# A change to a kernel

A Trainium2 kernel in Tile for eight cores. Each change is traced through the code before it is run; then its result is given, and at the end why.

## The inputs

From the reference program:

~~~python
kernel_name = 'mk_seq_postln_d1_jaxref_r2_72dee5'
_drawn_inputs = setup_float32
def setup_float32(seed: int=0):
    np.random.seed(seed)
    _w = jnp.asarray
    def _L0_attn_setup():
        import jax, jax.numpy as jnp
        import numpy as np
        D_MODEL = 512
        NUM_HEADS = 16
        B, S = (1, 2048)
        key = jax.random.key(0)
        kx, kq, kk, kv, ko = jax.random.split(key, 5)
        std = (1.0 / D_MODEL) ** 0.5
        def trunc(k):
            return std * jax.random.truncated_normal(k, -3.0, 3.0, (D_MODEL, D_MODEL), dtype=jnp.float32)
        return {'x': jax.random.normal(kx, (B, S, D_MODEL), dtype=jnp.float32), 'W_Q': trunc(kq), 'W_K': trunc(kk), 'W_V': trunc(kv), 'W_O': trunc(ko)}
    _L0_attn_in = _L0_attn_setup()
    def _L0_ffn_setup():
        import jax, jax.numpy as jnp
        import numpy as np
        B, S, D, E = (2, 1024, 512, 8)
        key = jax.random.key(0)
        ks = jax.random.split(key, 5)
        x = jax.random.normal(ks[0], (B, S, D), dtype=jnp.float32)
        router_w = jax.random.normal(ks[1], (E, D), dtype=jnp.float32) * 0.02
        router_b = jnp.zeros((E,), dtype=jnp.float32)
        expert_w = jax.random.normal(ks[2], (E, D, D), dtype=jnp.float32) * 0.02
        expert_b = jnp.zeros((E, D), dtype=jnp.float32)
        return {'x': x, 'router_w': router_w, 'router_b': router_b, 'expert_w': expert_w, 'expert_b': expert_b}
    _L0_ffn_in = _L0_ffn_setup()
    _d = {'L0_attn_x': _L0_attn_in['x'], 'L0_attn_W_Q': _L0_attn_in['W_Q'], 'L0_attn_W_K': _L0_attn_in['W_K'], 'L0_attn_W_V': _L0_attn_in['W_V'], 'L0_attn_W_O': _L0_attn_in['W_O'], 'L0_ffn_router_w': _L0_ffn_in['router_w'], 'L0_ffn_router_b': _L0_ffn_in['router_b'], 'L0_ffn_expert_w': _L0_ffn_in['expert_w'], 'L0_ffn_expert_b': _L0_ffn_in['expert_b']}
    _x0 = _d['L0_attn_x']
    _d['L0_attn_x'] = jax.random.normal(jax.random.fold_in(jax.random.key(0), 1), (8, 1024, 512), dtype=_x0.dtype)
    del _x0
    return _d
def setup_float32(seed=0):
    import zlib
    import numpy as np
    out = dict(_drawn_inputs(seed))
    spreads = {'L0_ffn_router_b': (0.0, 0.1), 'L0_ffn_expert_b': (0.0, 0.347)}
    factors = {}
    for name, (base, spread) in spreads.items():
        noise = np.random.default_rng([zlib.crc32(name.encode()), seed]).standard_normal(out[name].shape)
        drawn = base * np.exp(spread * noise) if base else spread * noise
        out[name] = jnp.asarray(drawn.astype(out[name].dtype))
    for name, factor in factors.items():
        out[name] = (out[name] * factor).astype(out[name].dtype)
    return out
def setup_inputs():
    return {k: jnp.asarray(v).astype(jnp.bfloat16) for k, v in setup_float32(0).items()}
~~~

## The kernel

This version passes the check below.

~~~python
from collections import deque
from contextlib import ExitStack
from concourse import mybir
import concourse.bass as bass
from concourse.libnrt import ArmIdentity
from concourse.replica_groups import get_dma_mask_from_physical
ALL = ("core_a", "core_b", "hbm")
def input_shard_spec():
    return {
        "L0_ffn_expert_w": (ALL, None, None),
    }
GROUPS = [(0, 1, 2, 3), (4, 5)]
GOF = {t: g for g, ts in enumerate(GROUPS) for t in ts}
NGS = [len(ts) + 7 for ts in GROUPS]
NG = max(NGS)
PER = [1.3, 1.3, 1.3, 1.7, 1.8]
FLAG = 6
LO, HI = 1e-15, 1e15
BLOCKS = [(0, 256), (256, 256), (512, 256), (768, 128), (896, 128)]
BY_LOGICAL = {a.logical: a for a in (ArmIdentity(k, n=128) for k in range(128))}
def mask_to_0(arm, r):
    base = arm.logical - arm.logical % 8
    return get_dma_mask_from_physical(int(BY_LOGICAL[base + r]), int(BY_LOGICAL[base]))
def kernel(tc, ins, outs):
    nc = tc.nc
    bf = mybir.dt.bfloat16
    f32 = mybir.dt.float32
    ACT = mybir.ActivationFunctionType
    ALU = mybir.AluOpType
    AX = mybir.AxisListType
    out = outs[0]
    x = ins["L0_attn_x"]
    W = [ins["L0_attn_W_" + c] for c in "QKVO"]
    rw, rb = ins["L0_ffn_router_w"], ins["L0_ffn_router_b"]
    ew, eb = ins["L0_ffn_expert_w"], ins["L0_ffn_expert_b"]
    NT = 8
    groups = [list(range(8))]
    with ExitStack() as st:
        cst = st.enter_context(tc.sbuf_pool(name="cst", bufs=1))
        wk = st.enter_context(tc.sbuf_pool(name="wk", bufs=2))
        pp = st.enter_context(tc.sbuf_pool(name="pp", bufs=3))
        ps_s = st.enter_context(tc.psum_pool(name="ps_s", bufs=5))
        ps_m = st.enter_context(tc.psum_pool(name="ps_m", bufs=3))
        dr = st.enter_context(tc.tile_pool(name="dr", bufs=1, space=bass.MemoryType.DRAM))
        ident = cst.tile([128, 128], bf, name="ident")
        ones = cst.tile([128, 128], bf, name="ones")
        desc = cst.tile([128, 8], f32, name="desc")
        mhalf = cst.tile([128, 1], f32, name="mhalf")
        i32 = mybir.dt.int32
        trii = cst.tile([128, 128], bf, name="trii")
        tri = cst.tile([128, 128], bf, name="tri")
        thr = cst.tile([128, 8, 4], f32, name="thr")
        low = cst.tile([128, 8, 8], f32, name="low")
        tix = cst.tile([128, NG, 8], f32, name="tix")
        ohall = cst.tile([128, NT, 8], bf, name="ohall")
        wall = cst.tile([128, NT], f32, name="wall")
        ohpad = cst.tile([128, 2, 128], bf, name="ohpad")
        ebp = cst.tile([128, 512], bf, name="ebp")
        rbb = cst.tile([128, 8], bf, name="rbb")
        xn = cst.tile([128, NT, 512], bf, name="xn")
        wn = cst.tile([128, 4, 4, 512], bf, name="wn")
        en = cst.tile([128, 4, 512], bf, name="en")
        xv = x.rearrange("b (t p) d -> p b t d", p=128)
        def wv(i):
            return W[i].rearrange("(t p) d -> p t d", p=128)
        nc.scalar.dma_start(out=wn[:, 0], in_=wv(0))
        nc.scalar.dma_start(out=wn[:, 2], in_=wv(2))
        for arm in tc.SwitchCoreId([mybir.EngineType.SP], n=128):
            mine = xv[:, arm.logical % 8]
            nc.sync.dma_start(out=xn[:, 0:2], in_=mine[:, 0:2])
            nc.sync.dma_start(out=wn[:, 1], in_=wv(1))
            nc.sync.dma_start(out=xn[:, 2:NT], in_=mine[:, 2:NT])
        nc.sync.dma_start(out=wn[:, 3], in_=wv(3))
        nc.sync.dma_start(out=en[:], in_=ew[0].rearrange("(t p) d -> p t d", p=128))
        rwn = cst.tile([8, 512], bf, name="rwn")
        nc.sync.dma_start(out=rwn[:], in_=rw[:, :])
        nc.vector.memset(ebp[:], 0.0)
        nc.sync.dma_start(out=ebp[0:8, :], in_=eb[:, :])
        nc.sync.dma_start(out=rbb[:], in_=rb[:].unsqueeze(0).to_broadcast([128, 8]))
        zer = cst.tile([128, 512], bf, name="zer")
        nc.vector.memset(zer[:], 0.0)
        nc.vector.memset(ones[:], 1.0)
        nc.vector.memset(mhalf[:], -0.5)
        nc.gpsimd.affine_select(out=ident[:], in_=ones[:], pattern=[[-1, 128]], compare_op=ALU.is_equal, fill=0.0, base=0, channel_multiplier=1)
        nc.vector.memset(ohpad[:], 0.0)
        nc.gpsimd.affine_select(out=tri[:], in_=ones[:], pattern=[[1, 128]], compare_op=ALU.is_gt, fill=0.0, base=0, channel_multiplier=-1)
        nc.gpsimd.affine_select(out=trii[:], in_=ones[:], pattern=[[1, 128]], compare_op=ALU.is_ge, fill=0.0, base=0, channel_multiplier=-1)
        nc.vector.memset(low[:], 1.0)
        nc.gpsimd.affine_select(out=low[:], in_=low[:], pattern=[[1, 8], [-1, 8]], compare_op=ALU.is_gt, fill=0.0, base=0, channel_multiplier=0)
        nc.gpsimd.iota(thr[:], pattern=[[0, 8], [128, 4]], base=0, channel_multiplier=0, allow_small_or_imprecise_dtypes=True)
        nc.gpsimd.iota(tix[:], pattern=[[1, NG], [0, 8]], base=0, channel_multiplier=0, allow_small_or_imprecise_dtypes=True)
        nc.gpsimd.iota(desc[:], pattern=[[-1, 8]], base=8, channel_multiplier=0, allow_small_or_imprecise_dtypes=True)
        xT = cst.tile([128, 4, 1024], bf, name="xT")
        wT = cst.tile([128, 4, 4, 512], bf, name="wT")
        eT = cst.tile([128, 4, 512], bf, name="eT")
        eTall = cst.tile([128, 8, 2048], bf, name="eTall")
        rwT = cst.tile([128, 4, 8], bf, name="rwT")
        QK = cst.tile([128, 4, 2, 1024], bf, name="QK")
        V = cst.tile([128, NT, 16, 33], bf, name="V")
        nc.vector.memset(V[:, :, :, 32:33], 1.0)
        rcall = cst.tile([128, NT, 16], f32, name="rcall")
        x1 = cst.tile([128, NT, 512], bf, name="x1")
        gat = [dr.tile([8, 128, 512], bf, name=f"gat{t}")[:].rearrange("r p f -> p r f") for t in range(3)]
        gat += [wn[:, 0:2].rearrange("p a b f -> p (a b) f"), wn[:, 2:4].rearrange("p a b f -> p (a b) f")]
        gat += [cst.tile([128, 8, 514 if t == FLAG else 512], bf, name=f"gat{t}")[:] for t in range(5, 8)]
        nc.vector.memset(gat[FLAG][:, :, 512:514], 0.0)
        xs = [dr.tile([n * 128, 512], bf, name=f"xs{g}") for g, n in enumerate(NGS)]
        ys = [dr.tile([n * 128, 512], bf, name=f"ys{g}") for g, n in enumerate(NGS)]
        xg0 = cst.tile([128, NGS[0], 512], bf, name="xg0")
        yg = xn
        sloti = cst.tile([128, NT], i32, name="sloti")
        tei = [cst.tile([128, n], i32, name=f"tei{g}") for g, n in enumerate(NGS)]
        evac = [0]
        def copy_alt(o, i):
            evac[0] += 1
            if evac[0] % 2:
                nc.vector.tensor_copy(o, i)
            else:
                nc.scalar.copy(o, i)
        def transpose4(dst, srcs, cp):
            p = ps_m.tile([128, 4, 128], bf, name="tp", tag="m")
            for j, s in enumerate(srcs):
                nc.tensor.transpose(p[:, j], s, ident[:])
            cp(dst, p[:])
        def do_xT(t, cp):
            transpose4(xT[:, :, t * 128:(t + 1) * 128], [xn[:, t, c * 128:(c + 1) * 128] for c in range(4)], cp)
        def do_wT(i, c, cp):
            transpose4(wT[:, i, c].rearrange("p (t o) -> p t o", t=4), [wn[:, i, t, c * 128:(c + 1) * 128] for t in range(4)], cp)
        def do_qk(hg, t0, n, cp):
            for i0 in range(0, n, 256):
                pq = ps_m.tile([128, 2, 256], f32, name="pq", tag="m")
                ts = slice(t0 + i0, t0 + i0 + 256)
                for i in range(2):
                    for c in range(4):
                        nc.tensor.matmul(pq[:, i], wT[:, i, c, hg * 128:(hg + 1) * 128], xT[:, c, ts], start=c == 0, stop=c == 3)
                cp(QK[:, hg, :, ts], pq[:])
        def do_v(t, cp):
            pv = ps_m.tile([128, 512], f32, name="pv", tag="m")
            for c in range(4):
                nc.tensor.matmul(pv[:], xT[:, c, t * 128:(t + 1) * 128], wT[:, 2, c], start=c == 0, stop=c == 3)
            cp(V[:, t, :, 0:32], pv[:].rearrange("p (h d) -> p h d", h=16))
        vcp = nc.vector.tensor_copy
        order = ExitStack()
        order.enter_context(tc.manual_schedule(engines={mybir.EngineType.PE, mybir.EngineType.SP, mybir.EngineType.Pool}))
        for t in range(2):
            do_xT(t, copy_alt)
        for i in range(2):
            for c in range(4):
                do_wT(i, c, copy_alt)
        for hg in range(4):
            do_qk(hg, 0, 256, vcp)
        for c in range(4):
            do_wT(2, c, copy_alt)
        for t in range(2):
            do_v(t, vcp)
        with tc.collective(replica_groups=groups, shared_outs=[eTall[:]] + gat, sems=NT + 1) as cc:
            def expert_bcast():
                inc = cc.remote_dma_broadcast_einops(eTall[:], eT[:].rearrange("p c o -> p (c o)"), remote_sem=cc.sems[NT], repeat="R p f -> S p R f")
                cc.wait_inc(cc.sems[NT], inc, acquire=[eTall[:]])
            def do_eT(c):
                transpose4(eT[:, c].rearrange("p (t o) -> p t o", t=4), [en[:, t, c * 128:(c + 1) * 128] for t in range(4)], vcp)
            def do_rwT():
                p = ps_m.tile([128, 4, 8], bf, name="tpr", tag="m")
                for c in range(4):
                    nc.tensor.transpose(p[:, c], rwn[:, c * 128:(c + 1) * 128], ident[0:8, 0:8])
                vcp(rwT[:], p[:])
            def layernorm(dst, h, on_act=False):
                st6 = wk.tile([128, 6], f32, name="st6")
                mv = wk.tile([128, 2], f32, name="mv")
                rs = wk.tile([128, 1], f32, name="rs")
                nc.vector.bn_stats(st6[:], h)
                nc.vector.bn_aggr(mv[:], st6[:])
                nc.vector.tensor_scalar_add(rs[:], mv[:, 1:2], 1e-5)
                nc.gpsimd.tensor_tensor(rs[:], rs[:], mhalf[:], op=ALU.pow)
                if on_act:
                    nb = wk.tile([128, 1], f32, name="nb")
                    nc.vector.scalar_tensor_tensor(nb[:], mv[:, 0:1], -1.0, rs[:], op0=ALU.mult, op1=ALU.mult)
                    nc.scalar.activation(dst, h, ACT.Identity, bias=nb[:], scale=rs[:])
                else:
                    nc.vector.tensor_scalar(dst, h, mv[:, 0:1], rs[:], op0=ALU.subtract, op1=ALU.mult)
            yns = {}
            state = {"tail": False}
            def post_yT(t):
                yT = wk.tile([128, 4, 128], bf, name="yT")
                transpose4(yT[:], [yns[t][:, c * 128:(c + 1) * 128] for c in range(4)], vcp)
                state[t] = dict(yT=yT)
            def post_o(t):
                yT = state[t]["yT"]
                po = ps_m.tile([128, 512], f32, name="po", tag="m")
                for c in range(4):
                    nc.tensor.matmul(po[:], yT[:, c], wT[:, 3, c], start=c == 0, stop=c == 3)
                h = wk.tile([128, 512], f32, name="h")
                nc.vector.tensor_add(h[:], po[:], xn[:, t])
                layernorm(x1[:, t], h[:])
            def post_x1T(t):
                x1T = wk.tile([128, 4, 128], bf, name="x1T", bufs=3)
                transpose4(x1T[:], [x1[:, t, c * 128:(c + 1) * 128] for c in range(4)], vcp)
                state[t]["x1T"] = x1T
            def post_router(t):
                x1T = state[t]["x1T"]
                pl = ps_m.tile([128, 8], f32, name="pl", tag="m")
                for c in range(4):
                    nc.tensor.matmul(pl[:], x1T[:, c], rwT[:, c], start=c == 0, stop=c == 3)
                lg = wk.tile([128, 8], f32, name="lg")
                lmax = wk.tile([128, 1], f32, name="lmax")
                nlm = wk.tile([128, 1], f32, name="nlm")
                ex = wk.tile([128, 8], f32, name="ex")
                sm = wk.tile([128, 1], f32, name="sm")
                oh = wk.tile([128, 8], f32, name="oh", bufs=3)
                m2 = wk.tile([128, 1], f32, name="m2")
                nc.vector.tensor_add(lg[:], pl[:], rbb[:])
                nc.vector.reduce_max(lmax[:], lg[:], axis=AX.X)
                nc.vector.tensor_scalar_mul(nlm[:], lmax[:], -1.0)
                nc.scalar.activation(ex[:], lg[:], ACT.Exp, bias=nlm[:], accum_out=sm[:])
                nc.vector.scalar_tensor_tensor(oh[:], lg[:], lmax[:], desc[:], op0=ALU.is_ge, op1=ALU.mult)
                nc.vector.reduce_max(m2[:], oh[:], axis=AX.X)
                if t in GOF:
                    nc.vector.tensor_scalar(ohall[:, t], oh[:], m2[:], None, op0=ALU.is_equal)
                else:
                    nc.vector.tensor_scalar(oh[:], oh[:], m2[:], None, op0=ALU.is_equal)
                nc.vector.reciprocal(wall[:, t:t + 1], sm[:])
                state[t].update(oh=oh)
            def post_ohT(t):
                op = ohpad[:, t % 2]
                nc.vector.tensor_copy(op[:, 0:8], ohall[:, t] if t in GOF else state[t]["oh"][:])
                pt = ps_m.tile([128, 128], bf, name="pt", tag="m")
                nc.tensor.transpose(pt[:], op, ident[:])
                ohT = wk.tile([128, 128], bf, name="ohT", bufs=8)
                vcp(ohT[:], pt[:])
                state[t]["ohT"] = ohT
            def post_bias(t, dense=False):
                ohT = state[t]["ohT"]
                pb = ps_s.tile([128, 512], f32, name="s") if state["tail"] else ps_m.tile([128, 512], f32, name="pb", tag="m")
                nc.tensor.matmul(pb[:], ohT[:], ebp[:], start=True, stop=dense or t not in GOF)
                if t in GOF and not dense:
                    nc.tensor.matmul(pb[:], ident[:], yg[:, t], start=False, stop=True)
                    state[t]["acc"] = pb
                else:
                    acc = wk.tile([128, 512], f32, name="acc", bufs=1)
                    vcp(acc[:], pb[:])
                    state[t]["acc"] = acc
            def post_expert(t, e):
                x1T, acc, oh = state[t]["x1T"], state[t]["acc"], state[t]["oh"]
                pe = ps_s.tile([128, 512], f32, name="s") if t == 7 else ps_m.tile([128, 512], f32, name="pe", tag="m")
                for c in range(4):
                    nc.tensor.matmul(pe[:], x1T[:, c], eTall[:, e, c * 512:(c + 1) * 512], start=c == 0, stop=c == 3)
                nc.vector.scalar_tensor_tensor(acc[:], pe[:], oh[:, e:e + 1], acc[:], op0=ALU.mult, op1=ALU.add)
            def unsafe_rows(ot):
                ok = wk.tile([128, 128], bf, name="ok", bufs=1)
                cn = wk.tile([128, 1], f32, name="cn", bufs=1)
                rc = rcall[:].rearrange("p t h -> p (t h)")
                nc.vector.tensor_scalar(ok[:], rc, LO, None, op0=ALU.is_ge)
                nc.vector.scalar_tensor_tensor(ok[:], rc, HI, ok[:], op0=ALU.is_le, op1=ALU.mult)
                nc.vector.tensor_reduce(cn[:], ok[:], axis=AX.X, op=ALU.add)
                nc.vector.tensor_scalar(ot[:, 512:514], cn[:].to_broadcast([128, 2]), -1.0, 128.0, op0=ALU.mult, op1=ALU.add)
            def any_unsafe():
                fs = wk.tile([128, 1], f32, name="fs", bufs=1)
                fb = wk.tile([128, 1], bf, name="fb", bufs=1)
                fi = wk.tile([128, 1], i32, name="fi", bufs=1)
                nc.vector.tensor_reduce(fs[:], gat[FLAG][:, 1:8, 512], axis=AX.X, op=ALU.add)
                nc.vector.tensor_add(fb[:], fs[:], state["ot", FLAG][:, 512:513])
                pf = ps_m.tile([128, 1], f32, name="pf", tag="m")
                nc.tensor.matmul(pf[:], ones[:], fb[:], start=True, stop=True)
                vcp(fi[:], pf[:])
                return nc.values_load(fi[0:1, 0:1], min_val=0, max_val=1 << 20, skip_runtime_bounds_check_because="a sum of at most 131072 counts")
            def safe_attention(t):
                yns[t] = wk.tile([128, 512], bf, name="yn", bufs=4)
                PT = xT[:, 0:1].rearrange("p a (k q) -> p (a k) q", q=128)
                n = (t + 1) * 128
                sc = float(32 ** -0.5)
                for h in range(16):
                    r, hg = h % 4 * 32, h // 4
                    mx = wk.tile([128, 2], f32, name="mx", bufs=1)
                    nb = wk.tile([128, 1], f32, name="nbs", bufs=1)
                    rc = wk.tile([128, 1], f32, name="rc", bufs=1)
                    P = pp.tile([128, 4, 512], bf, name="P")
                    hs = []
                    for i, c0 in enumerate(range(0, n, 512)):
                        w = min(512, n - c0)
                        s = ps_s.tile([128, 512], f32, name="s")
                        nc.tensor.matmul(s[:, 0:w], QK[r:r + 32, hg, 0, t * 128:t * 128 + 128], QK[r:r + 32, hg, 1, c0:c0 + w], start=True, stop=True, tile_position=(r, 0))
                        hh = wk.tile([128, 512], f32, name="h")
                        vcp(hh[:, 0:w], s[:, 0:w])
                        if c0 + w == n:
                            v = hh[:, w - 128:w]
                            nc.gpsimd.affine_select(out=v, in_=v, pattern=[[-1, 128]], compare_op=ALU.is_ge, fill=-3.0e38, base=0, channel_multiplier=1)
                        nc.vector.reduce_max(mx[:, i:i + 1], hh[:, 0:w], axis=AX.X)
                        hs.append((i, w, hh))
                    if len(hs) == 2:
                        nc.vector.tensor_tensor(mx[:, 0:1], mx[:, 0:1], mx[:, 1:2], op=ALU.max)
                    nc.vector.tensor_scalar_mul(nb[:], mx[:, 0:1], -sc)
                    for i, w, hh in hs:
                        nc.scalar.activation(P[:, i, 0:w], hh[:, 0:w], ACT.Exp, bias=nb[:], scale=sc)
                    for k0 in range(0, t + 1, 4):
                        m = min(4, t + 1 - k0)
                        p = ps_m.tile([128, 4, 128], bf, name="tp", tag="m")
                        for k in range(m):
                            nc.tensor.transpose(p[:, k], P[:, k0 // 4, k * 128:k * 128 + 128], ident[:])
                        vcp(PT[:, k0:k0 + m], p[:, 0:m])
                    y = ps_m.tile([128, 33], f32, name="y", tag="m")
                    for k in range(t + 1):
                        nc.tensor.matmul(y[:], PT[:, k], V[:, k, h], start=k == 0, stop=k == t)
                    nc.vector.reciprocal(rc[:], y[:, 32:33])
                    nc.vector.tensor_scalar(yns[t][:, h * 32:h * 32 + 32], y[:, 0:32], rc[:], None, op0=ALU.mult)
            def safe_path():
                with tc.For_i(0, 8) as b:
                    nc.sync.dma_start(out=xn[:], in_=xv[:, bass.ds(b, 1)].rearrange("p b t d -> p (b t) d"))
                    for t in range(NT):
                        do_xT(t, vcp)
                    for hg in range(4):
                        do_qk(hg, 0, 1024, vcp)
                    for t in range(NT):
                        do_v(t, vcp)
                    for t in range(NT):
                        safe_attention(t)
                        post_yT(t)
                        post_o(t)
                        post_x1T(t)
                        post_router(t)
                        if t in GOF:
                            vcp(state[t]["oh"][:], ohall[:, t])
                        post_ohT(t)
                        post_bias(t, True)
                        for e in range(8):
                            post_expert(t, e)
                        ot = wk.tile([128, 512], bf, name="ot", bufs=3)
                        h2 = wk.tile([128, 512], f32, name="h")
                        nc.vector.scalar_tensor_tensor(h2[:], state[t]["acc"][:], wall[:, t:t + 1], x1[:, t], op0=ALU.mult, op1=ALU.add)
                        layernorm(ot[:], h2[:])
                        nc.sync.dma_start(out=out[bass.ds(b, 1), t * 128:t * 128 + 128, :].rearrange("b p d -> (b p) d"), in_=ot[:])
            def post_final(t):
                if t == FLAG:
                    ot = cst.tile([128, 514], bf, name="otf")
                    unsafe_rows(ot)
                else:
                    ot = wk.tile([128, 512], bf, name="ot", bufs=3)
                text = ot[:, 0:512]
                h2 = wk.tile([128, 512], f32, name="h")
                nc.vector.scalar_tensor_tensor(h2[:], state[t]["acc"][:], wall[:, t:t + 1], x1[:, t], op0=ALU.mult, op1=ALU.add)
                layernorm(text, h2[:], state["tail"])
                for arm in tc.SwitchCoreId([mybir.EngineType.Pool], n=128):
                    r = arm.logical % 8
                    if r == 0:
                        cc.wait_inc(cc.sems[t], sum(mask_to_0(arm, k).bit_count() for k in range(1, 8)), acquire=[gat[t][:, 1:8]])
                    else:
                        to = BY_LOGICAL[arm.logical - r]
                        cc.remote_dma(gat[t][:, r], ot[:], remote_sem=cc.sems[t], pid=to.pa.pnc, routing_id=arm.pa.rid, dma_engine_mask=mask_to_0(arm, r))
                state["ot", t] = ot
            def post_store(t):
                for arm in tc.SwitchCoreId([mybir.EngineType.SP], n=128):
                    if arm.logical % 8 == 0:
                        nc.sync.dma_start(out=out[0, t * 128:t * 128 + 128, :], in_=state["ot", t][:, 0:512])
                        nc.sync.dma_start(out=out[1:8, t * 128:t * 128 + 128, :].rearrange("r p f -> p r f"), in_=gat[t][:, 1:8, 0:512])
            def dispatch(g):
                ts = GROUPS[g]
                n, ng = len(ts), NGS[g]
                a, b = ts[0], ts[-1] + 1
                cum = ps_m.tile([128, n + 1, 8], f32, name="cum", tag="m")
                for t in range(n + 1):
                    if t < n:
                        nc.tensor.matmul(cum[:, t], tri[:], ohall[:, a + t], start=t == 0, stop=True, skip_group_check=True)
                    for u in range(t):
                        nc.tensor.matmul(cum[:, t], ones[:], ohall[:, a + u], start=False, stop=t == n and u == n - 1, skip_group_check=True)
                cnt = wk.tile([128, 8, 4], f32, name="cnt", bufs=1)
                T = wk.tile([128, 8], f32, name="T", bufs=1)
                S8 = wk.tile([128, 8, 8], f32, name="S8", bufs=1)
                S = wk.tile([128, 8], f32, name="S", bufs=1)
                En = wk.tile([128, 8], f32, name="En", bufs=1)
                S128 = wk.tile([128, 8], f32, name="S128", bufs=1)
                sl = wk.tile([128, 4, 8], f32, name="sl", bufs=1)
                slot = wk.tile([128, 4], f32, name="slot", bufs=1)
                ti = wk.tile([128, NG, 8], f32, name="ti", bufs=1)
                te = wk.tile([128, NG], f32, name="te", bufs=1)
                nc.vector.tensor_tensor(cnt[:], cum[:, n].unsqueeze(2).to_broadcast([128, 8, 4]), thr[:], op=ALU.is_gt)
                nc.vector.tensor_reduce(T[:], cnt[:], axis=AX.X, op=ALU.add)
                nc.vector.tensor_tensor(S8[:], T[:].unsqueeze(1).to_broadcast([128, 8, 8]), low[:], op=ALU.mult)
                nc.vector.tensor_reduce(S[:], S8[:], axis=AX.X, op=ALU.add)
                nc.vector.tensor_scalar_mul(S128[:], S[:], 128.0)
                nc.vector.tensor_tensor(sl[:, 0:n], cum[:, 0:n], S128[:].unsqueeze(1).to_broadcast([128, n, 8]), op=ALU.add)
                nc.vector.tensor_tensor(sl[:, 0:n], sl[:, 0:n], ohall[:, a:b], op=ALU.mult)
                nc.vector.tensor_reduce(slot[:, 0:n], sl[:, 0:n], axis=AX.X, op=ALU.add)
                nc.vector.tensor_scalar_min(sloti[:, a:b], slot[:, 0:n], float(ng * 128 - 1))
                sc = []
                for t in ts:
                    i = nc.gpsimd.indirect_dma_start(out=xs[g][:, :], out_offset=bass.IndirectOffsetOnAxis(ap=sloti[:, t:t + 1], axis=0), in_=x1[:, t], in_offset=None)
                    for k in sc:
                        tc.declare_no_dep(i.ins, k.ins, reason="the scatters write distinct rows")
                    sc.append(i)
                state["sc", g] = sc
                nc.vector.tensor_add(En[:], S[:], T[:])
                nc.vector.tensor_tensor(ti[:, 0:ng], En[:].unsqueeze(1).to_broadcast([128, ng, 8]), tix[:, 0:ng], op=ALU.is_le)
                nc.vector.tensor_reduce(te[:, 0:ng], ti[:, 0:ng], axis=AX.X, op=ALU.add)
                nc.vector.tensor_scalar_min(te[:, 0:ng], te[:, 0:ng], 7.0)
                nc.vector.tensor_copy(tei[g][:], te[:, 0:ng])
            def gload(g):
                ng = NGS[g]
                parts = [(xg0[:, 0:2], 0, 2), (xg0[:, 2:6], 2, 6), (xg0[:, 6:ng], 6, ng)] if g == 0 else [(xT[:].rearrange("p a (b f) -> p (a b) f", f=512), 0, 8), (en[:], 8, ng)]
                for buf, a, b in parts:
                    ld = nc.sync.dma_start(out=buf[:, 0:b - a], in_=xs[g][a * 128:b * 128, :].rearrange("(i p) d -> p i d", p=128))
                    for k in state["sc", g]:
                        tc.add_manual_dep(ld.ins, k.ins.name, mybir.DependencyInfo(mybir.DependencyClass.Sync, mybir.DependencyReason.DATA), reason="reads the scattered rows")
                    for i in range(a, b):
                        state["xg", g, i] = buf[:, i - a]
            def greg(g, i):
                state["reg", g, i] = nc.values_load(
                    tei[g][0:1, i:i + 1], engines=(mybir.EngineType.PE,), min_val=0, max_val=7,
                    skip_runtime_bounds_check_because="a count of expert ends clamped to 7")
            def gx(g, i):
                xgT = wk.tile([128, 4, 128], bf, name="xgT", bufs=2)
                transpose4(xgT[:], [state["xg", g, i][:, c * 128:(c + 1) * 128] for c in range(4)], nc.scalar.copy if state["tail"] else vcp)
                state["g", g, i] = xgT
            def gm(g, i):
                xgT = state["g", g, i]
                r = state["reg", g, i]
                pe = ps_m.tile([128, 512], f32, name="pe", tag="m")
                for c in range(4):
                    nc.tensor.matmul(pe[:], xgT[:, c], eTall[:, bass.ds(r, 1), c * 512:(c + 1) * 512].rearrange("p a f -> p (a f)"), start=c == 0, stop=c == 3)
                ysb = wk.tile([128, 512], bf, name="ysb", bufs=8)
                nc.scalar.copy(ysb[:], pe[:])
                nc.gpsimd.dma_start(out=ys[g][i * 128:(i + 1) * 128, :], in_=ysb[:])
            def combine(g):
                for t in GROUPS[g]:
                    nc.gpsimd.indirect_dma_start(out=yg[:, t], out_offset=None, in_=ys[g][:, :], in_offset=bass.IndirectOffsetOnAxis(ap=sloti[:, t:t + 1], axis=0))
            def zero_xs():
                for g, n in enumerate(NGS):
                    nc.sync.dma_start(out=xs[g][:, :].rearrange("(i p) d -> p i d", p=128), in_=zer[:].unsqueeze(1).to_broadcast([128, n, 512]))
            def item(cost, f, *a):
                return cost, lambda: f(*a)
            done = set()
            def proj(f, *a):
                f(*a)
                done.add((f, *a[:2]))
            def l_proj(q0):
                t = q0 // 128
                return ([item(0.3, proj, do_xT, t, vcp), item(0.3, proj, do_xT, t + 1, vcp), item(1.05, proj, do_qk, 0, q0, 256, vcp),
                         item(1.05, proj, do_v, t, vcp), item(1.05, proj, do_v, t + 1, vcp)]
                        + [item(1.05, proj, do_qk, hg, q0, 256, copy_alt if q0 < 768 else vcp) for hg in range(1, 4)])
            def need(*key):
                while key not in done:
                    c, f = fill.popleft()
                    f()
                    clk[0] += c
            def chain_of(q0, nq, *end):
                ts = range(q0 // 128, (q0 + nq) // 128)
                return ([[item(0.3, post_yT, t) for t in ts], [item(1.05, post_o, t) for t in ts]] + ([[]] if nq > 128 else [])
                        + [[item(0.3, post_x1T, t) for t in ts], [item(0.2, post_router, t) for t in ts], [item(0.07, post_ohT, t) for t in ts] + list(end)])
            def l_group(g):
                r = [item(0.3, gx, g, 0)]
                for i in range(NGS[g]):
                    if i + 1 < NGS[g]:
                        r.append(item(0.3, gx, g, i + 1))
                    if i + 4 < NGS[g]:
                        r.append(item(0.1, greg, g, i + 4))
                    r.append(item(1.05, gm, g, i))
                return r
            def l_out(ts):
                r = []
                for t in ts:
                    r.append(item(0.35, post_bias, t))
                    if t not in GOF:
                        r += [item(1.05, post_expert, t, e) for e in range(8)]
                    r.append(item(0, post_final, t))
                    r.append(item(0, post_store, t))
                return r
            chain = deque()
            fill = deque()
            lazy = []
            clk = [0.0]
            def lazily(delay, items):
                lazy.extend((clk[0] + delay, c, f) for c, f in items)
            def consume(budget, stage=True):
                todo = deque(chain.popleft() if stage and chain else ())
                while todo or budget > 0:
                    late = next((v for v in lazy if v[0] <= clk[0]), None)
                    if todo:
                        c, f = todo.popleft()
                    elif fill:
                        c, f = fill.popleft()
                    elif late:
                        lazy.remove(late)
                        _, c, f = late
                    else:
                        return
                    f()
                    budget -= c
                    clk[0] += c
            def start(g):
                dispatch(g)
                gload(g)
                lazily(6, [item(0.1, greg, g, i) for i in range(4)])
                lazily(12, l_group(g) + [item(0, finish, g)])
            def finish(g):
                combine(g)
                lazy[0:0] = [(clk[0] + 7, c, f) for c, f in l_out(GROUPS[g])]
            def av(q0, nq, hg, yp, kts, Ps, last):
                nkt, nqt = (q0 + nq) // 128, nq // 128
                for kt in kts:
                    if kt > 1:
                        need(do_v, kt, vcp)
                for i, kt in enumerate(kts):
                    o0 = max(0, kt * 128 - q0)
                    for h in range(4):
                        for a in range(o0 // 128, nqt):
                            nc.tensor.matmul(yp[:, a, h], Ps[:, h, i * nq + a * 128 - o0:i * nq + a * 128 - o0 + 128], V[:, kt, hg * 4 + h],
                                             start=kt == 0 and h == 0 and a == 0, stop=kt == nkt - 1 or (a == 0 and nqt == 2 and kt == nkt - 2), skip_group_check=True)
                if last:
                    t0 = q0 // 128
                    rc = rcall[:, t0:t0 + nqt, hg * 4:hg * 4 + 4].unsqueeze(3)
                    nc.vector.reciprocal(rc, yp[:, :, :, 32:33])
                    for a in range(nqt):
                        nc.vector.tensor_tensor(yns[t0 + a][:, hg * 128:(hg + 1) * 128].rearrange("p (h d) -> p h d", h=4), yp[:, a, :, 0:32],
                                                rcall[:, t0 + a, hg * 4:hg * 4 + 4].unsqueeze(2).to_broadcast([128, 4, 32]), op=ALU.mult)
            fill.extend(l_proj(256) + [item(0, zero_xs)] + [item(0.3, do_wT, 3, c, vcp) for c in range(4)] + [item(0.3, do_rwT)])
            fill.extend(l_proj(512) + [item(0.3, do_eT, c) for c in range(4)] + [item(0, expert_bcast)] + l_proj(768))
            pend = None
            for bi, (q0, nq) in enumerate(BLOCKS):
                kpu = 512 // nq
                nkt = (q0 + nq) // 128
                nqt = nq // 128
                def after_first(b):
                    end = {1: [item(0.5, start, 0)], 2: [item(0.5, start, 1)]}
                    end.update({b: [item(0, lambda t=t: lazily(0, l_out((t,))))] for b, t in ((3, 6), (4, 7))})
                    stages = chain_of(*BLOCKS[b], *end.get(b, ()))
                    for i, v in enumerate(stages):
                        if i < len(chain):
                            chain[i] = chain[i] + v
                        else:
                            chain.append(v)
                per = PER[bi]
                for a in range(nqt):
                    yns[q0 // 128 + a] = wk.tile([128, 512], bf, name="yn", bufs=4)
                for hg in range(4):
                    yp = None
                    for k0 in range(0, nkt, kpu):
                        kts = list(range(k0, min(nkt, k0 + kpu)))
                        ss = []
                        if q0:
                            need(do_qk, hg, q0 // 256 * 256)
                        for h in range(4):
                            s = ps_s.tile([128, 512], f32, name="s")
                            ss.append(s)
                        n = 0
                        for i, kt in enumerate(kts):
                            o0 = max(0, kt * 128 - q0)
                            n = i * nq + nq - o0
                            for h in range(4):
                                r = h * 32
                                nc.tensor.matmul(ss[h][:, i * nq:n], QK[r:r + 32, hg, 1, kt * 128:(kt + 1) * 128],
                                                 QK[r:r + 32, hg, 0, q0 + o0:q0 + nq], start=True, stop=True, tile_position=(r, 0))
                        Ps = pp.tile([128, 4, 512], bf, name="P")
                        for h in range(4):
                            nc.scalar.activation(Ps[:, h, 0:n], ss[h][:, 0:n], ACT.Exp, scale=float(32 ** -0.5))
                        for i, kt in enumerate(kts):
                            if kt * 128 >= q0:
                                v = Ps[:, :, i * nq:i * nq + 128]
                                if i == 1 and nq == 256:
                                    nc.gpsimd.affine_select(out=v, in_=v, pattern=[[0, 4], [1, 128]], compare_op=ALU.is_ge, fill=0.0, base=0, channel_multiplier=-1)
                                else:
                                    nc.vector.tensor_tensor(v, v, trii[:].unsqueeze(1).to_broadcast([128, 4, 128]), op=ALU.mult)
                        c = clk[0]
                        clk[0] += 1.0
                        consume(per)
                        clk[0] = max(clk[0], c + 2.1)
                        if pend is not None:
                            av(*pend)
                        if bi and hg == 0 and k0 == 0:
                            after_first(bi - 1)
                        if yp is None:
                            yp = ps_m.tile([128, nqt, 4, 33], f32, name="yp", tag="m")
                        pend = (q0, nq, hg, yp, kts, Ps, kts[-1] == nkt - 1)
            av(*pend)
            after_first(4)
            state["tail"] = True
            while chain or lazy:
                c = clk[0]
                consume(2.4)
                clk[0] = max(clk[0], c + 1.0)
            unsafe = any_unsafe()
            order.close()
        with tc.If(unsafe):
            safe_path()
~~~

## The check

Each version is built for the chip and then run in the instruction-level simulator with its race detector on. The run must end, and the outputs must be finite and agree with the reference within bounds. A version can fail by a data race, a semaphore race, a deadlock, NaN or inf, wrong values, a read of memory that it has not written, or a refusal by the build. The simulator fills memory that was never written with NaN and refuses most reads of bytes that still belong to an earlier tile. Tile gives a tile its slot at its first write; tiles of one tag take their slots in the order in which the code first writes them, while other ready work may be reordered; a deadlock over slots is found when the kernel is built. The race detector takes semaphore waits and drains, with what follows from them, as order. Queue order serves between TensorE's matmuls and transposes, except in the row-tile case below; on another engine it does not order a compute instruction's write after an earlier compute instruction's read, whatever the distance. It also counts as data races, when nothing orders them, two engines on one PSUM bank and 32-partition quadrant, reads included; two matmuls from different row tiles of one tiling mode into one bank and quadrant; and two Pool instructions in which different Q7 cores both read or both write the same 16 partitions, the cores being counted from each operand's start partition. A wait on an engine's compute instruction covers its earlier compute instructions. Most reads of SBUF or PSUM bytes last written under another tensor's name are refused, padding included.

## Change 1, to the kernel above

~~~diff
--- before.py
+++ after.py
@@ -14,6 +14,7 @@
 NGS = [len(ts) + 7 for ts in GROUPS]
 NG = max(NGS)
 PER = [1.3, 1.3, 1.3, 1.7, 1.8]
+TAIL = [1.0, 4.2, 1.0, 3.2, 1.0, 2.4]
 FLAG = 6
 LO, HI = 1e-15, 1e15
 BLOCKS = [(0, 256), (256, 256), (512, 256), (768, 128), (896, 128)]
@@ -172,12 +173,14 @@
                 nc.vector.bn_aggr(mv[:], st6[:])
                 nc.vector.tensor_scalar_add(rs[:], mv[:, 1:2], 1e-5)
                 nc.gpsimd.tensor_tensor(rs[:], rs[:], mhalf[:], op=ALU.pow)
+                last = None
                 if on_act:
                     nb = wk.tile([128, 1], f32, name="nb")
-                    nc.vector.scalar_tensor_tensor(nb[:], mv[:, 0:1], -1.0, rs[:], op0=ALU.mult, op1=ALU.mult)
+                    last = nc.vector.scalar_tensor_tensor(nb[:], mv[:, 0:1], -1.0, rs[:], op0=ALU.mult, op1=ALU.mult)
                     nc.scalar.activation(dst, h, ACT.Identity, bias=nb[:], scale=rs[:])
                 else:
                     nc.vector.tensor_scalar(dst, h, mv[:, 0:1], rs[:], op0=ALU.subtract, op1=ALU.mult)
+                return last
             yns = {}
             state = {"tail": False}
             def post_yT(t):
@@ -257,7 +260,8 @@
                 fs = wk.tile([128, 1], f32, name="fs", bufs=1)
                 fb = wk.tile([128, 1], bf, name="fb", bufs=1)
                 fi = wk.tile([128, 1], i32, name="fi", bufs=1)
-                nc.vector.tensor_reduce(fs[:], gat[FLAG][:, 1:8, 512], axis=AX.X, op=ALU.add)
+                first = nc.vector.tensor_reduce(fs[:], gat[FLAG][:, 1:8, 512], axis=AX.X, op=ALU.add)
+                tc.add_manual_dep(first.ins, state["ln", 7].ins.name, mybir.DependencyInfo(mybir.DependencyClass.NoSync, mybir.DependencyReason.SCHED_ONLY), reason="not ahead of the last rows")
                 nc.vector.tensor_add(fb[:], fs[:], state["ot", FLAG][:, 512:513])
                 pf = ps_m.tile([128, 1], f32, name="pf", tag="m")
                 nc.tensor.matmul(pf[:], ones[:], fb[:], start=True, stop=True)
@@ -323,7 +327,7 @@
                         post_bias(t, True)
                         for e in range(8):
                             post_expert(t, e)
-                        ot = wk.tile([128, 512], bf, name="ot", bufs=3)
+                        ot = wk.tile([128, 512], bf, name="ot", bufs=1)
                         h2 = wk.tile([128, 512], f32, name="h")
                         nc.vector.scalar_tensor_tensor(h2[:], state[t]["acc"][:], wall[:, t:t + 1], x1[:, t], op0=ALU.mult, op1=ALU.add)
                         layernorm(ot[:], h2[:])
@@ -332,20 +336,25 @@
                 if t == FLAG:
                     ot = cst.tile([128, 514], bf, name="otf")
                     unsafe_rows(ot)
+                    ot = ot[:]
                 else:
-                    ot = wk.tile([128, 512], bf, name="ot", bufs=3)
+                    ot = xn[:, t]
                 text = ot[:, 0:512]
                 h2 = wk.tile([128, 512], f32, name="h")
                 nc.vector.scalar_tensor_tensor(h2[:], state[t]["acc"][:], wall[:, t:t + 1], x1[:, t], op0=ALU.mult, op1=ALU.add)
-                layernorm(text, h2[:], state["tail"])
+                state["ln", t] = layernorm(text, h2[:], state["tail"])
+                state["ot", t] = ot
+                soon.append((clk[0] + 1.5, lambda: post_send(t)))
+                soon.append((clk[0] + 4.0, lambda: post_store(t)))
+            def post_send(t):
+                ot = state["ot", t]
                 for arm in tc.SwitchCoreId([mybir.EngineType.Pool], n=128):
                     r = arm.logical % 8
                     if r == 0:
                         cc.wait_inc(cc.sems[t], sum(mask_to_0(arm, k).bit_count() for k in range(1, 8)), acquire=[gat[t][:, 1:8]])
                     else:
                         to = BY_LOGICAL[arm.logical - r]
-                        cc.remote_dma(gat[t][:, r], ot[:], remote_sem=cc.sems[t], pid=to.pa.pnc, routing_id=arm.pa.rid, dma_engine_mask=mask_to_0(arm, r))
-                state["ot", t] = ot
+                        cc.remote_dma(gat[t][:, r], ot, remote_sem=cc.sems[t], pid=to.pa.pnc, routing_id=arm.pa.rid, dma_engine_mask=mask_to_0(arm, r))
             def post_store(t):
                 for arm in tc.SwitchCoreId([mybir.EngineType.SP], n=128):
                     if arm.logical % 8 == 0:
@@ -417,7 +426,7 @@
                     nc.tensor.matmul(pe[:], xgT[:, c], eTall[:, bass.ds(r, 1), c * 512:(c + 1) * 512].rearrange("p a f -> p (a f)"), start=c == 0, stop=c == 3)
                 ysb = wk.tile([128, 512], bf, name="ysb", bufs=8)
                 nc.scalar.copy(ysb[:], pe[:])
-                nc.gpsimd.dma_start(out=ys[g][i * 128:(i + 1) * 128, :], in_=ysb[:])
+                nc.sync.dma_start(out=ys[g][i * 128:(i + 1) * 128, :], in_=ysb[:])
             def combine(g):
                 for t in GROUPS[g]:
                     nc.gpsimd.indirect_dma_start(out=yg[:, t], out_offset=None, in_=ys[g][:, :], in_offset=bass.IndirectOffsetOnAxis(ap=sloti[:, t:t + 1], axis=0))
@@ -460,10 +469,10 @@
                     if t not in GOF:
                         r += [item(1.05, post_expert, t, e) for e in range(8)]
                     r.append(item(0, post_final, t))
-                    r.append(item(0, post_store, t))
                 return r
             chain = deque()
             fill = deque()
+            soon = []
             lazy = []
             clk = [0.0]
             def lazily(delay, items):
@@ -471,6 +480,9 @@
             def consume(budget, stage=True):
                 todo = deque(chain.popleft() if stage and chain else ())
                 while todo or budget > 0:
+                    for v in [v for v in soon if v[0] <= clk[0]]:
+                        soon.remove(v)
+                        v[1]()
                     late = next((v for v in lazy if v[0] <= clk[0]), None)
                     if todo:
                         c, f = todo.popleft()
@@ -490,7 +502,7 @@
                 lazily(6, [item(0.1, greg, g, i) for i in range(4)])
                 lazily(12, l_group(g) + [item(0, finish, g)])
             def finish(g):
-                combine(g)
+                soon.append((clk[0] + 2.5, lambda: combine(g)))
                 lazy[0:0] = [(clk[0] + 7, c, f) for c, f in l_out(GROUPS[g])]
             def av(q0, nq, hg, yp, kts, Ps, last):
                 nkt, nqt = (q0 + nq) // 128, nq // 128
@@ -571,9 +583,9 @@
             av(*pend)
             after_first(4)
             state["tail"] = True
-            while chain or lazy:
+            while chain or lazy or soon:
                 c = clk[0]
-                consume(2.4)
+                consume(TAIL[5 - len(chain)] if chain else 2.4)
                 clk[0] = max(clk[0], c + 1.0)
             unsafe = any_unsafe()
             order.close()
~~~

### Trace

1. The diff, in order.
 - `TAIL`: six budgets for the last loop.
 - `layernorm`: returns the VectorE `nb` instruction when `on_act`, else None.
 - `any_unsafe`: the reduce over `gat[FLAG]` gains a NoSync edge to `state["ln", 7]`.
 - `safe_path`: tag `ot` in `wk` goes from 3 slots to 1.
 - `post_final`: the row buffer becomes `xn[:, t]` (512 bf16) except for t = 6, where it is `otf`; the send moves to `post_send`, queued in `soon` at +1.5, and the store at +4.0.
 - `gm`: the `ys` store moves from the Pool queue to SP.
 - `l_out`: loses `post_store`. `consume` drains `soon`. `finish` delays `combine` by 2.5. The last loop also runs while `soon` holds entries.

2. `TAIL[5 - len(chain)]`. Can the index fail? `chain_of(896, 128)` gives yT, o, x1T, router and ohT plus end: five stages, as the extra `[]` needs nq > 128. Block 4 has 4 head groups and nkt = 8 with kpu = 4, so 8 `consume` calls. `after_first(3)` adds five stages after the first call, leaving seven calls to pop them. The chain is empty when `after_first(4)` runs. The lengths are 5, 4, 3, 2, 1, giving indices 0 to 4. No error.

3. Does the last loop end, and is every `soon` entry run? `consume` with an empty chain has budget 2.4, so its `while` body runs at least once and due entries are popped. With nothing late it returns, and `clk[0] = max(clk[0], c + 1.0)` moves time on. After post_final(7) the send becomes due within two trips and the store within about four. Removing entries iterates over a copied list. The loop ends only with `soon` empty, so every send is emitted before `any_unsafe()` and inside the collective.

4. Could `combine(g)` be emitted after the `post_bias` that reads `yg[:, t]`? If `finish` runs at clk = c, combine is due at c + 2.5 and `l_out` at c + 7. Each trip drains `soon` with the current clk before it computes `late` with that same clk, and no drained function changes clk. `need` moves clk outside `consume`, but the next `consume` drains first. At clk ≥ c + 7 the combine has run. The lambdas close over the parameters `g` and `t`, so no late binding occurs. Likewise post_send(t) is inserted before post_store(t) with an earlier time; if both are due in one trip, insertion order keeps send first.

5. New writes to `xn[:, t]`. What else touches these bytes? For t = 0 to 5: `do_xT` reads them, `post_o` reads them as the residual (`po[:], xn[:, t]`), combine writes them as `yg`, and the matmul `ident[:], yg[:, t]` reads them into pb. Only then does `layernorm(text, h2[:], ...)` write them; h2 comes from acc, which is that matmul's result, so the data itself follows the read. For t = 7 the residual read in post_o leads to x1, the router and h2, again before the write. All accesses go through the one tile `xn`, since `yg = xn` is the same name, so the hazards are visible to the tracker. Slices for different t do not overlap. The send and the store read after the write. No `xn[:, t]` write comes later in the normal path.

6. The safe path reloads `xn` by DMA. Could it overwrite a row still being sent? It stands after the collective, and the sends are recorded accesses of `xn`. The previous 3-slot `ot` also needed the end of a send before reuse: seven row tiles over three slots. How `remote_dma` reports the end of its local read is in code left out. The branch also requires a nonzero `unsafe`, which needs a reciprocal outside 1e-15 to 1e15; scores from unit-variance inputs and roughly unit-gain weights do not produce one. This stays a small residue.

7. Operands. `unsafe_rows(ot)` gets the tile and `ot = ot[:]` follows. `state["ot", FLAG][:, 512:513]` slices that view. The send pairs `gat[t][:, r]` with `ot`: 512 with 512, or 514 with 514 for t = 6. The store takes `[:, 0:512]`. Names and shapes agree. No new bytes are read before being written: `otf` columns 512:514 come from `unsafe_rows` and 0:512 from layernorm.

8. `state["ln", 7].ins`: is it None? `after_first(4)` queues l_out((7,)) only through a chain stage popped after `state["tail"] = True`. So post_final(7) runs with `on_act` true and `last` is an instruction. The edge follows the form of gload: `first` depends on the earlier instruction. Both are VectorE instructions, so NoSync queue order suffices for an edge carrying no data. Cycle? ln 7 needs `rs` from Pool; Pool may first wait for sends of earlier tiles, none of which needs `first`. `SCHED_ONLY` is an enum name whose definition is not printed.

9. `nc.sync.dma_start(out=ys[g]...)`: legal on SP, bf16 to bf16, SBUF to DRAM. The Trainium skill's DMA page says two DMAs on one queue are not ordered and a dependent one must wait on the completion semaphore. Does combine wait? It reads `ys[g][:, :]` of a tracked DRAM tile, so each store is a RAW predecessor, and no `declare_no_dep` covers `ys`. The gather is issued on Pool after waits on the SP stores. Order closes through semaphores, not through queue sharing.

10. Deadlock between the ordered queues? A cycle needs combine(0) ahead of the group 1 scatters on Pool and a group 0 store behind gload(1) on SP. But store 0 is emitted before combine(0), combine(0) would be before the scatters, and those are before gload(1); the needed order contradicts emission. All three ordered queues follow one emission order and every dependency points backwards in it. Across cores: core 0's `wait_inc` needs sends from cores 1 to 7, whose sends wait on their own work and the earlier expert broadcast. A post_store stalling SP on core 0 therefore ends.

11. Slots. `ysb` has 8 slots against 11 and 9 stores; each store is emitted with its copy, before the next allocation. `acc` has one slot: l_out((6,)) precedes l_out((7,)) in `lazy`, and group 1 items inserted in front use PSUM acc. xgT (2 slots) alternates within one group, and group 1 follows group 0 in the list. x1T and oh (3 slots) hold at most 6 and 7 live late. The safe path's single `ot` is written, stored and reused in turn. SBUF falls by two 1 KiB slots.

12. Do delayed sends disturb received buffers or semaphores? Each t keeps its own `cc.sems[t]`, one wait with the same sum, and its own `gat[t]`. gat[3] and gat[4] lie over wn; delaying the send only makes remote writes later. The reduce on `gat[FLAG]` still follows post_send(6)'s `wait_inc` with acquire.

13. Weighing. No certain fault was found. The riskiest new access is the layernorm write into `xn[:, t]`, which was `yg` a moment earlier; it closes through `nc.tensor.matmul(pb[:], ident[:], yg[:, t], ...)`, whose result h2 needs. What remains is the send's source release and scheduler behaviour over slots. The forecast is that it passes.

Verdict before the run: it passes the check (chance of passing: 84 in 100).

### Result

The version passed the check.

## Why change 1 passed

A near version deadlocked:

~~~text
concourse.bass_interp.DeadlockException: Deadlock detected!
Tile ot_3097 (needed by I-3107, InstTensorScalarPtr from kernel.py::182) is waiting for a slot of tag 'ot' (without tag= or offset=, a tile's tag is its name) of pool 'wk' (bufs=3); all of that tag's slots are held by ot_3055, ot_3069, ot_3083.
Tile h_3443 (needed by I-3444, InstTensorScalarPtr from kernel.py::343) is waiting for a slot of tag 'h' (without tag= or offset=, a tile's tag is its name) of pool 'wk' (bufs=2); all of that tag's slots are held by h_3098, h_3427.
[cut]
~~~

From that version to this one (the hunks that bear on the fault; 5 others are left out):

~~~diff
--- before.py
+++ after.py
@@ -337,6 +337,7 @@
                     ot = cst.tile([128, 514], bf, name="otf")
                     unsafe_rows(ot)
+                    ot = ot[:]
                 else:
-                    ot = wk.tile([128, 512], bf, name="ot", bufs=3)
+                    ot = xn[:, t]
                 text = ot[:, 0:512]
                 h2 = wk.tile([128, 512], f32, name="h")
@@ -344,6 +345,6 @@
                 state["ln", t] = layernorm(text, h2[:], state["tail"])
                 state["ot", t] = ot
-                lazily(1.5, [item(0, post_send, t)])
-                lazily(4.0, [item(0, post_store, t)])
+                soon.append((clk[0] + 1.5, lambda: post_send(t)))
+                soon.append((clk[0] + 4.0, lambda: post_store(t)))
             def post_send(t):
                 ot = state["ot", t]
@@ -479,4 +481,7 @@
                 todo = deque(chain.popleft() if stage and chain else ())
                 while todo or budget > 0:
+                    for v in [v for v in soon if v[0] <= clk[0]]:
+                        soon.remove(v)
+                        v[1]()
                     late = next((v for v in lazy if v[0] <= clk[0]), None)
                     if todo:
~~~

The easiest place to break is the row buffer between `post_final` and the delayed `post_send` and `post_store`. Here `ot = xn[:, t]` gives each of the seven rows (otf serves t = 6) its own bytes in an already allocated tile, so no later row waits for an earlier send to free a slot.

The near version took the row from tag `ot` with `bufs=3` and queued sends with `lazily(1.5, ...)` and stores with `lazily(4.0, ...)`, at the end of `lazy`, behind the remaining `l_out` items that `finish` had put at its front. The message shows the slots full: ot_3097 waits, with ot_3055, ot_3069 and ot_3083 holding all three slots; the even spacing of 14 likely marks t = 0 to 3 with no send between. h_3098, created next to ot_3097, cannot be released until I-3107 writes that row. A later `h2`, h_3443, then lacks a slot. Likely its layernorm's `nc.gpsimd.tensor_tensor` stands ahead of the freeing send on Pool, whose order is kept; that closes the cycle.

The rule behind the message: a slot returns only when its tile's users have run. Before change 1 the send was inside `post_final` with the store next, so three slots sufficed.

Draining `soon` first brings sends forward, but three `post_bias` costs of 0.35 make 1.05, under 1.5: uninterrupted, four rows still precede the first send (that mix not run).

On a chip. No chip run of this version is shown, and a pass in the simulator leaves that open.

The trace in hindsight. The forecast was right. Step 5 decided it: for t = 0 to 5 the new row write to `xn[:, t]` follows its last read through the `yg[:, t]` matmul, and for t = 7 it follows the residual read in `post_o`.

The trace did not name the danger the near run shows. Step 6 noted "seven row tiles over three slots" but applied it only to the safe path's reload, and step 11 counted ysb, acc, xgT, x1T and oh without following tag `h`, which the message names, or saying what late sends would do to `ot` slots.

Steps 6 and 8 rested on left-out lines: the release of a send's source and the definition of `SCHED_ONLY`. The pass settles the build's acceptance of `SCHED_ONLY` and the open slot doubt of step 13; the safe path's reload against a pending send is not shown by it.

To carry over. When a change delays the send or store that frees a pooled tile, count how many tiles of that tag are written before the first delayed release is emitted, and compare that with `bufs`, along with what an engine kept in order must run before that release.
